# A change to a kernel

A Trainium2 kernel in raw Bass. Each change is traced through the code before it is run; then its result is given, and at the end why.

## The inputs

From the reference program:

~~~python
kernel_name = 'mk_perceiver_d1_seqx_r2_9a9650'
~~~

The reference program's inputs, by name, type and shape:

~~~text
x: float32 [16, 64, 512]
ctx_768: float32 [16, 1601, 384]
L0_xattn_ln1_g: float32 [512]
L0_xattn_ln1_b: float32 [512]
L0_xattn_ln2_g: float32 [384]
L0_xattn_ln2_b: float32 [384]
L0_xattn_Wq: float32 [512, 512]
L0_xattn_bq: float32 [512]
L0_xattn_Wk: float32 [384, 512]
L0_xattn_bk: float32 [512]
L0_xattn_Wv: float32 [384, 512]
L0_xattn_bv: float32 [512]
L0_xattn_Wo: float32 [512, 512]
L0_xattn_bo: float32 [512]
L0_attn_Wq: float32 [512, 512]
L0_attn_bq: float32 [512]
L0_attn_Wk: float32 [512, 512]
L0_attn_bk: float32 [512]
L0_attn_Wv: float32 [512, 512]
L0_attn_bv: float32 [512]
L0_attn_Wo: float32 [512, 512]
L0_attn_bo: float32 [512]
L0_attn_rel_emb: float32 [1023, 32]
L0_ffn_W1: float32 [2048, 512]
L0_ffn_b1: float32 [2048]
L0_ffn_W2: float32 [512, 2048]
L0_ffn_b2: float32 [512]
~~~

## The kernel

This version passes the check below. Parts that the changes do not touch are left out, as marked.

~~~python
from contextlib import ExitStack
import concourse.bass as bass
from concourse import mybir
F32 = mybir.dt.float32
F16 = mybir.dt.float16
BF16 = mybir.dt.bfloat16
ALU = mybir.AluOpType
ACT = mybir.ActivationFunctionType
AX = mybir.AxisListType
P = 128
def build_program(nc, A, out):
    B, L, D = A["x"].shape
    _, S, DC = A["ctx_768"].shape
    E = A["L0_xattn_Wq"].shape[1]
    ROWS = B * L
    NT = ROWS // P
    KD, KC, KE = D // P, DC // P, E // P
    FT = S // P
    TAIL = S - FT * P
    NJ = FT + 1
    NP = B // 2
    CH = 4
    NCH = (NJ + CH - 1) // CH
    NL = (NJ + 1) // 2
    LEAD = 6
    STATS_AT = [0, 2, 2, 2, 2, 2, 3]
# ... lines 27 to 33 stand in the diff
    ctx = ExitStack()
    with ctx:
        def sb(name, shape, dt=F32):
            return ctx.enter_context(nc.sbuf_tensor(name, shape, dt))
        def sem(name):
            return ctx.enter_context(nc.semaphore(name))
        bank = [ctx.enter_context(nc.psum_tensor(f"bank{i}", [P, 512], F32)) for i in range(2)]
        s_ps = ctx.enter_context(nc.psum_tensor("s_ps", [P, 2048], F32))
        scores_ps = [s_ps[:, 0:1024], s_ps[:, 1024:2048]]
        u_ps = ctx.enter_context(nc.psum_tensor("u_ps", [P, 512], F32))
# ... lines 44 to 57 stand in the diff
        vec = sb("vec", [P, NVEC])
        vec_s = sb("vec_s", [P, NVEC])
# ... lines 60 to 70 left out
        area = sb("area", [P, AREA // 4])
        def carve(at, shape, dt=F32):
            size = 1
            for n in shape[1:]:
                size *= n
            size *= mybir.dt.size(dt)
            assert at % 4 == 0 and at + size <= AREA, (at, size)
            v = area[0:shape[0], at // 4:(at + size + 3) // 4]
            v = v if dt == F32 else v.bitcast(dt)
            if len(shape) > 2:
                letters = "abcde"[:len(shape) - 1]
                v = v.rearrange(f"p ({' '.join(letters)}) -> p {' '.join(letters)}", **{l: n for l, n in zip(letters[1:], shape[2:])})
            return v, at + (size + 3) // 4 * 4
        at = 0
        wq, at = carve(at, [P, KD, E])
        wk, at = carve(at, [P, KC, E])
        wqT, at = carve(at, [P, KE, D])
        wkT, at = carve(at, [P, KE, DC + 1])
        wqk, at = carve(at, [P, KD, DC + 1])
        xwo, _ = carve(0, [P, KE, D])
# ... lines 91 to 97 stand in the diff
        ln_ve, ln_at = carve(ln_at, [P, NT])
# ... lines 99 to 116 stand in the diff
        small, at = carve(at, [P, 80])
        DENSE_BIG = at
        WPIECE = 4 * F // 4
        wsum_raw, _ = carve(0, [P, 4, WPIECE])
        def pair(shape, dt=F32):
            nonlocal at
            v0, at = carve(at, shape, dt)
            v1, at = carve(at, shape, dt)
            return [v0, v1]
        a_sb, at = carve(at, [P, KC, ROWS])
        raw = pair([P, 2, NJ, DC])
        y, free = carve(at - 2 * NJ * DC * 4, [P, NT, D])
        padded, free = carve(free, [P, KC + KD + KE, 32])
# ... lines 130 to 132 left out
        yw, _ = carve(at - 2 * KC * CH * P * 4, [P, D])
        pb, at = carve(at, [P, NK])
# ... lines 135 to 140 left out
        mx, at = carve(at, [P, NCH])
        mone, at = carve(at, [P, 1])
        mq, at = carve(at, [P, 1])
        ebias, at = carve(at, [P, 1])
        zs, at = carve(at, [P, 3])
        zt, at = carve(at, [P, 1])
        rz, at = carve(at, [P, 2])
        pT = yT_all[:, KC, :].rearrange("p (s k) -> p s k", k=P)
        NSLOT = ROWS // P
        at = 0
        awq, at = carve(at, [P, KD, D])
        awk, at = carve(at, [P, KD, D])
        awv, at = carve(at, [P, KD, D])
        awo, at = carve(at, [P, KD, D])
        cnat, at = carve(at, [P, DC])
        assert at <= DENSE_KEPT
# ... lines 157 to 162 stand in the diff
        yT, at = carve(at, [P, KD, P])
        q2T, at = carve(at, [P, KD, P])
        k2T, at = carve(at, [P, KD, P])
# ... lines 166 to 172 stand in the diff
        ctxT, at = carve(at, [P, KD, P])
# ... lines 174 to 191 stand in the diff
        WSUM, WSCALE, WTHR, WNTHR, BMAX, FS, FINV, BEXP = 56, 28, 30, 32, 39, 40, 41, 42
        ksc = sm(48, KD)
        skew = nc.dram_tensor("skew", (P, H * REL), F32, kind="Internal").ap()
        ws, wr, ww = bank[0], bank[1], max_ps
# ... lines 196 to 202 stand in the diff
                    "xvo_taken padding_zeroed vectors_padded part_rows_ps part_rows_out").split()
        names += ("key_stats_done key_moments_done negmu_ready var_ready rstd_ready key_normed key_normed_v key_turned "
# ... lines 205 to 212 stand in the diff
        names += ("q_ps q_taken k_ps k_taken v_ps v_taken relative_ps relative_taken skew_stored skew_loaded").split()
# ... lines 214 to 222 left out
        wraw_loaded = [sem(f"wraw_loaded{i}") for i in range(4)]
# ... lines 224 to 233 stand in the diff
        PT_USES = [(k, q, g) for k in range(NP + 2) for q, g in ((k - 1, 0), (k - 2, NCH), (k - 1, 1), (k - 1, 2), (k - 1, 3))
# ... lines 235 to 250 stand in the diff
        def stat_at(u, j):
# ... lines 252 to 270 left out
        @block.sync
# ... lines 272 to 279 stand in the diff
                b = p % 2
                for u in range(2):
                    if 2 * k < FT:
                        full = ctx_in[2 * p + u, 0:FT * P, :].rearrange("(p j) d -> p j d", j=FT)
                        sp.dma_start(raw[b][:, u, 2 * k:2 * k + 2, :], full[:, 2 * k:2 * k + 2, :]).then_inc(raw_loaded[b][k], 16)
                    else:
                        sp.dma_start(raw[b][0:TAIL, u, FT, :], ctx_in[2 * p + u, FT * P:S, :]).then_inc(raw_loaded[b][k], 16)
            def load_next(p, k):
                sp.wait_ge(s["tile_weighted"], NJ * (p - 2) + min(2 * k + 2, NJ))
# ... lines 289 to 296 stand in the diff
            for k in range(NL):
                load_pair(1, k)
            def load_for_sum(i):
                if i >= 4:
                    sp.wait_ge(s["wsum_done"], 2 * (i - 3))
                src = w_piece(i)
                sp.dma_start(wsum_raw[:, i % 4, :].rearrange("p (c e) -> p c e", c=src.shape[1]), src).then_inc(wsum_loaded[i % 4], 16)
            sp.wait_ge(s["a_ready"], 2 * KC)
# ... lines 305 to 313 stand in the diff
                for k in range(NL):
                    load_next(p, k)
                    if p in (4, 5) and k in (2, 5):
                        load_for_sum(2 * p - 4 + (k - 2) // 3)
# ... lines 318 to 336 stand in the diff
                sp.dma_start(skew, gs.rearrange("p h r -> p (h r)")).then_inc(s["skew_stored"], 16)
            def skew_load(t):
                sp.wait_ge(s["skew_stored"], 16 * (t + 1))
                for v in range(2):
                    src = bass.AP(tensor=skew.tensor, offset=v * L * H * REL + L - 1, ap=[[H * REL - 1, L], [REL, H], [1, L]])
                    sp.dma_start(rsk[v * L:(v + 1) * L, :, :], src).then_inc(s["skew_loaded"], 16)
            def store(t):
                wait_alone(sp, s["out_ready"], t + 1)
                sp.dma_start(out_rows[rows(t), :], ot).then_inc(s["stored"], 16)
            def dense(t, proj, att, ffn):
# ... lines 347 to 355 stand in the diff
            sp.wait_ge(s["stored"], 16 * NT)
        @block.gpsimd
        def _(pool):
            pool.memset(ones_f[:, :], 1.0).then_inc(s["consts_ready"], 1)
            pool.memset(minus_half[:, :], -0.5).then_inc(s["consts_ready"], 1)
            pool.wait_ge(s["consts_ready"], 2)
            pool.affine_select(out=ident_f[:, :], in_=ones_f[:, :], compare_op=ALU.is_equal, fill=0.0, base=0,
                               pattern=[[-1, P]], channel_multiplier=1).then_inc(s["ident_ready"], 1)
# ... lines 364 to 368 left out
            def rstd(p, g):
                b, n = p % 2, 4 if g < NB - 1 else 2
                sl = slice(4 * g, 4 * g + n)
                pool.wait_ge(s["var_ready"], NB * p + g + 1)
                pool.tensor_tensor(rs[b][:, sl], ve[b][:, sl], minus_half[:, 0:n], ALU.pow).then_inc(s["rstd_ready"], 1)
                pool.wait_ge(s["negmu_ready"], NB * p + g + 1)
                pool.wait_ge(s["rstd_ready"], NB * p + g + 1)
            def norm(p, j, u):
# ... lines 377 to 384 stand in the diff
                    pool.wait_ge(s["xvo_taken"], WO_OUT + XVO_ROW)
# ... lines 386 to 403 left out
            def dense(t, proj, att, ffn):
                if proj:
                    pw(VE1, RS1, t, "ln1_var", "ln1_rstd")
                if att:
                    pool.wait_ge(s["ln2_var"], t)
                    pool.tensor_tensor(ln2_r[:, t - 1:t], sm(VE2), minus_half[:, 0:1], ALU.pow).then_inc(s["ln2_rstd"], 1)
                if ffn:
                    pool.wait_ge(s["att_out_taken"], t - LF + 1)
                    at_least(pool, s["out_ready"], t - LF)
                    pool.tensor_tensor(xb2, tile(t - LF), fb2, ALU.add).then_inc(s["residual2_ready"], 1)
# ... lines 414 to 442 stand in the diff
                    act.wait_ge(s["xT_ready"], t + 1)
                    act.copy(yT_all[:, :, t * P:(t + 1) * P], xb3[t % 3][:, :].rearrange("p (c r) -> p c r", c=KD)).then_inc(s["yT_out"], 1)
            def xvo_out(i, src):
                act.wait_ge(s["xvo_ps"], i + 1)
# ... lines 447 to 454 stand in the diff
                else:
# ... lines 456 to 462 stand in the diff
            def magnitude(i, half):
                if half == 0:
                    act.wait_ge(wsum_loaded[i % 4], 16 * (i // 4 + 1))
                part = wsum_raw[:, i % 4, half * WPIECE // 2:(half + 1) * WPIECE // 2]
                act.activation(part, part, ACT.Abs, bias=0.0, scale=1.0, accum_out=sm(WSUM + 2 * i + half)).then_inc(s["wsum_done"], 1)
# ... lines 468 to 477 left out
            def exps(q, part):
                act.wait_ge(s["exp_bias_ready"], q + 1)
                src, sl = ((s_ps[:, 0:CH * P], slice(0, CH * P)), (max_ps[:, 0:TAIL], slice(FT * P, NK)),
# ... lines 481 to 487 left out
                at_least(act, s["tile_weighted"], before)
# ... lines 489 to 538 left out
            def k_out(t):
# ... lines 540 to 542 left out
                for m in range(KD):
                    act.activation(k2T[:, m, :], ww[:, m * P:(m + 1) * P], ACT.Identity, bias=ksc[:, m:m + 1],
                                   scale=DH ** -0.5).then_inc(s["k_taken"], 1)
            def g_out(t):
                act.wait_ge(s["relative_ps"], t + 1)
                at_least(act, s["skew_stored"], 16 * t)
                for h in (2, 3, 0, 1):
                    act.copy(gs[:, KD * h:KD * (h + 1), :].rearrange("p a b -> p (a b)"), hbank[h]).then_inc(s["relative_taken"], 1)
            def z_out(t):
# ... lines 552 to 612 stand in the diff
            ins.then_inc(s["part_rows_ps"], 1)
# ... lines 614 to 616 left out
            def sum_parts(dst, i, m, n):
                pe.wait_ge(s["part_rows_out"], i + 1)
                for e in range(n):
                    ins = pe.matmul(dst[:, e:e + 1], part_rows[0:m, i, e * P:(e + 1) * P], ones_f[0:m, 0:1], start=True, stop=True)
# ... lines 621 to 626 stand in the diff
                    ins = pe.matmul(tb[c][:, 0:DC + 1], wqT[:, e, c * P:(c + 1) * P], wkT[:, e, :], start=(e == 0), stop=(e == KE - 1))
                ins.then_inc(s["query_weights_ps"], 1)
# ... lines 629 to 644 left out
            def fold(h, m, dst):
                if m == 0:
                    pe.wait_ge(s["yT_out"], NT // 2 * (h + 1))
                    pe.wait_ge(s["query_weights_out"], OUT_C)
                for c in range(KD):
                    ins = pe.matmul(dst[:, :], wqk[:, c, m * P:(m + 1) * P], yT_all[:, c, h * 512:(h + 1) * 512], start=(c == 0), stop=(c == KD - 1))
# ... lines 651 to 663 stand in the diff
                    for e in range(KE):
                        ins = pe.matmul(dst[:, :], wvT[:, e, m * P:(m + 1) * P], xwo[:, e, :], start=(e == 0), stop=(e == KE - 1))
# ... lines 666 to 669 left out
            def extra(j):
                kind, i = EXTRA[j]
                dst = (u_ps, max_ps)[j % 2]
# ... lines 673 to 709 left out
            def scores(p, ch):
# ... lines 711 to 738 left out
            def weighted(q, j):
# ... lines 740 to 742 left out
                if j % CH == 0:
                    pe.wait_ge(s["pt_taken"], PT_COUNT[q, j // CH] + 1)
                for u in range(2):
                    ins = pe.matmul(u_ps[u * L:(u + 1) * L, 0:DC], pT[0:m, j % NSLOT, u * L:(u + 1) * L], raw[b][0:m, u, j, :],
                                    start=(j == 0), stop=(j == NJ - 1))
# ... lines 748 to 763 stand in the diff
                pe.wait_ge(s["context_scaled"], r + 1)
# ... lines 765 to 767 left out
            for p in range(NP + 2):
                q, r = p - 1, p - 2
                for b in range(NB):
# ... lines 771 to 793 left out
                    if p < NP and b == NB - 1:
# ... lines 795 to 811 stand in the diff
                    ins = pe.matmul(ws[:, :], cT[:, c, rows(t)], xwvo[:, c, :], start=(c == 0), stop=(c == KC - 1))
                ins.then_inc(s["xattn_ps"], 1)
# ... lines 814 to 819 stand in the diff
                    for v in range(2):
                        for h in range(HC):
# ... lines 822 to 836 left out
            def att_turn(t):
# ... lines 838 to 843 left out
            def y_turn(t):
                pe.wait_ge(s["y_ready"], t + 1)
                for c in range(KD):
                    ins = pe.transpose(ws[:, c * P:(c + 1) * P], yn[:, c * P:(c + 1) * P], ident_f[:, :])
                ins.then_inc(s["y_turned"], 1)
# ... lines 849 to 855 stand in the diff
                for f in range(KF // 4 * quarters[0], KF // 4 * (quarters[-1] + 1)):
# ... lines 857 to 860 left out
            def att_values(t):
# ... lines 862 to 879 left out
            def att_o(t):
                pe.wait_ge(s["values_taken"], t + 1)
                for c in range(KD):
                    ins = pe.matmul(ws[:, :], ctxT[:, c, :], awo[:, c, :], start=(c == 0), stop=(c == KD - 1))
# ... lines 884 to 889 stand in the diff
                    for h in range(HC):
# ... lines 891 to 893 left out
            def values(t):
# ... lines 895 to 906 left out
                ins.then_inc(s["z_turned"], 1)
# ... lines 908 to 960 stand in the diff
            def stats(w):
                p, j = w // NJ, w % NJ
                b, m = p % 2, P if j < FT else TAIL
                if w == 0:
                    dve.wait_ge(s["padding_set"], 2)
# ... lines 966 to 973 left out
                if j % 2 or j == NJ - 1:
                    g = j // 2
                    sl = slice(4 * g, 4 * g + (4 if g < NB - 1 else 2))
# ... lines 977 to 989 stand in the diff
                src = (x_sb, y)[i]
                half = range(NT // 2 * h, NT // 2 * (h + 1))
                for t in half:
# ... lines 993 to 996 left out
                    dve.bn_stats(ln_st[:, t, :], src[:, t, :]).then_inc(s["ln_stat"], 1)
# ... lines 998 to 1002 left out
            def row_norm(i, h):
                src = (x_sb, y)[i]
# ... lines 1005 to 1020 left out
                dve.tensor_scalar(a_sb[:, c, h * 512:(h + 1) * 512], src[:, :], u_const[:, c:c + 1], cols("xattn_ln2_g", c), ALU.add,
                                  ALU.mult).then_inc(s["a_ready"], 1)
# ... lines 1023 to 1056 left out
            def context(r):
                dve.wait_ge(s["tile_weighted"], NJ * (r + 1))
                dve.wait_ge(s["reciprocal_ready"], r + 1)
                at_least(dve, s["pt_turned"], PT_COUNT[r - 1, NCH] + 1 if r >= 1 else 0)
                dve.tensor_scalar(cnat, u_ps[:, 0:DC], rz[:, r % 2:r % 2 + 1], None, ALU.mult).then_inc(s["context_scaled"], 1)
            chain = [0]
            def link(ins):
                chain[0] += 1
# ... lines 1065 to 1072 stand in the diff
                dve.tensor_reduce(small[0:1, 45:46], max_ps[0:1, 2 * P:3 * P], AX.X, ALU.max).then_inc(s["b1_max_step"], 1)
                dve.wait_ge(s["b1_max_step"], 2)
                dve.tensor_scalar(ksc[:, :], vec[:, VEC["attn_bk"][0]:VEC["attn_bk"][0] + KD], DH ** -0.5, None, ALU.mult).then_inc(s["b1_step"], 1)
                link(dve.tensor_scalar(sm(WTHR, 2), sm(WSCALE, 2), 1.0 / (F * D), 1e-8, ALU.mult, ALU.max))
                dve.tensor_scalar(sm(WNTHR, 2), sm(WTHR, 2), -0.5, None, ALU.mult).then_inc(s["wthr_ready"], 1)
                dve.wait_ge(s["wthr_ready"], 1)
# ... lines 1079 to 1090 stand in the diff
                for b in range(NB):
                    if 0 <= q < NP and b == 0:
# ... lines 1093 to 1107 left out
                    if 0 <= r and b == 1:
# ... lines 1109 to 1126 stand in the diff
                dve.bn_stats(sm(stat, 6), src).then_inc(s[a], 1)
                wait_alone(dve, s[a], t + 1)
                dve.bn_aggr(sm(mvc, 2), sm(stat, 6)).then_inc(s[b], 1)
                dve.wait_ge(s[b], t + 1)
                dve.tensor_scalar(sm(vec_), sm(mvc + 1), EPS, None, ALU.add).then_inc(s[c_], 1)
                dve.wait_ge(s[d_], t + 1)
                dve.tensor_scalar(dst, src, sm(mvc), sm(rsc), ALU.subtract, ALU.mult).then_inc(s[e_], 1)
# ... lines 1134 to 1136 left out
                dve.tensor_scalar(ssb.rearrange("p (h c) b -> p h (c b)", h=HC), s_ps[:, :].rearrange("p (h n) -> p h n", h=HC)[:, :, 0:KD * L], 1e5, -1e5, ALU.min, ALU.max).then_inc(s["clip_done"], 1)
# ... lines 1138 to 1146 left out
                dve.tensor_reduce(rows16[:, 1, :], psb, AX.X, ALU.add).then_inc(s["rowsum_done"], 1)
# ... lines 1148 to 1199 left out
            def result(t):
# ... lines 1201 to 1203 left out
                dve.scalar_tensor_tensor(out=ot, in0=u_ps[:, :], scalar=sm(FINV), in1=xb2, op0=ALU.mult, op1=ALU.add).then_inc(s["out_ready"], 1)
            def dense(t, proj, att, ffn):
                if ffn:
                    z_low(t - LF)
# ... lines 1208 to 1233 stand in the diff
                    z_norm(t + 1 - LF)
# ... lines 1235 to 1237 left out
def kernel(**inputs):
    import numpy as _np
# ... lines 1240 to 1248 stand in the diff
    out = nc.dram_tensor("out_dram", inputs["x"].shape, _mybir.dt.float32, kind="ExternalOutput").ap()
    build_program(nc, args, out)
    return _run(nc, [arrays], core_ids=[0]).results[0]["out_dram"]
~~~

## The check

Each version is built for the chip and then run in the instruction-level simulator with its race detector on. The run must end, and the outputs must be finite and agree with the reference within bounds. A version can fail by a data race, a semaphore race, a deadlock, NaN or inf, wrong values, a read of memory that it has not written, or a refusal by the build. The simulator fills memory that was never written with NaN and refuses most reads of bytes that still belong to an earlier tile.

## Change 1, to the kernel above

~~~diff
--- before.py
+++ after.py
@@ -27,7 +27,7 @@
     NB = (NJ + 1) // 2
     NK = FT * P + TAIL
     WARM = 20
-    LF = 8
+    LF = 2
     SMALL_AT = 6
     SCALE = float(E) ** -0.5
     EPS = 1e-5
@@ -44,14 +44,13 @@
         max_ps = ctx.enter_context(nc.psum_tensor("max_ps", [P, 512], F32))
         ones_f = sb("ones_f", [P, P])
         ident_f = sb("ident_f", [P, P])
-        ident_h = sb("ident_h", [P, P], F16)
         minus_half = sb("minus_half", [P, 16])
         x_sb = sb("x_sb", [P, NT, D])
         VEC = {}
         rows = 0
         for key, n in (("xattn_ln1_g", KD), ("xattn_ln1_b", KD), ("xattn_bq", KE), ("xattn_bk", KE),
                        ("xattn_ln2_g", KC), ("xattn_ln2_b", KC), ("xattn_bv", KE), ("attn_bq", KD),
-                       ("attn_bk", KD), ("ffn_b1", A["L0_ffn_b1"].shape[0] // P)):
+                       ("attn_bk", KD), ("ffn_b1", A["L0_ffn_W1_turned"].shape[1] // P)):
             VEC[key] = (rows, n)
             rows += n
         NVEC = rows
@@ -91,7 +90,6 @@
         xwv, _ = carve(KD * E * 4, [P, KC, E])
         wvT, _ = carve((KD + KC) * E * 4, [P, KE, DC])
         DENSE_KEPT = at
-        vec_rows, _ = carve(at, [NVEC, P])
         xwvo, at = carve(at, [P, KC, D])
         ln_st, ln_at = carve(at, [P, NT, 6])
         ln_mv, ln_at = carve(ln_at, [P, NT, 2])
@@ -99,18 +97,16 @@
         ln_r, ln_at = carve(ln_at, [P, NT])
         abv, _ = carve(at, [P, D])
         xvo_bias, at = carve(at, [P, D])
-        F = A["L0_ffn_b1"].shape[0]
+        F = A["L0_ffn_W1_turned"].shape[1]
         KF = F // P
-        H = D // A["L0_attn_rel_emb"].shape[1]
+        H = D // A["L0_attn_rel_emb_turned"].shape[0]
         DH = D // H
         HC = P // DH
         HP = H // 2
         REL = 2 * L
-        MAXP = (A["L0_attn_rel_emb"].shape[0] + 1) // 2
+        MAXP = (A["L0_attn_rel_emb_turned"].shape[1] + 1) // 2
         rows16, _ = carve(at, [P, 5, H])
-        rel_rows, at = carve(at, [REL, HC, DH])
         relT, at = carve(at, [P, REL])
-        anti_f, at = carve(at, [P, P])
         xbo, at = carve(at, [P, D])
         abo, at = carve(at, [P, D])
         fb2, at = carve(at, [P, D])
@@ -157,6 +153,7 @@
         at = DENSE_BIG
         w1T, at = carve(at, [P, KD, F], F16)
         w2T, at = carve(at, [P, KF, D], F16)
+        wraw = pair([P, WPIECE])
         ln2_mv, at = carve(at, [P, NT, 2])
         ln2_r, at = carve(at, [P, NT])
         yn, at = carve(at, [P, D])
@@ -166,7 +163,6 @@
         v2, at = carve(at, [P, 2, D // 2])
         gs, at = carve(at, [P, H, REL])
         rsk, at = carve(at, [P, H, L])
-        early_wraw = [carve(at + i * WPIECE * 4, [P, WPIECE])[0] for i in range(2)]
         ssb, at = carve(at, [P, H, L])
         psb, at = carve(at, [P, H, L])
         ptT, at = carve(at, [P, HP, P])
@@ -174,18 +170,14 @@
         zn, at = carve(at, [P, D])
         zh, at = carve(at, [P, KD, P], F16)
         zl, at = carve(at, [P, KD, P], F16)
-        wneg, _ = carve(at, [P, WPIECE], F16)
-        wter = [carve(at + (i + 1) * WPIECE * 2, [P, WPIECE], F16)[0] for i in range(3)]
+        xb2, at = carve(at, [P, D])
+        xc, at = carve(at, [P, D])
+        wraw += [carve(at + i * WPIECE * 4, [P, WPIECE])[0] for i in range(2)]
         gf, at = carve(at, [P, KF, P])
         gh, at = carve(at, [P, KF, P], F16)
         gl, at = carve(at, [P, KF, P], F16)
-        xb2, at = carve(at, [P, D])
-        ot, at = carve(at, [P, D])
-        xc, at = carve(at, [P, D])
-        wraw = [None, None]
-        for i in range(2):
-            wraw[i], at = carve(at, [P, WPIECE])
-        wraw += early_wraw
+        ot, _ = carve(at, [P, D])
+        wneg, at = carve(at, [P, WPIECE], F16)
         def sm(a, n=1):
             return small[:, a:a + n]
         STAT1, MV1, VE1, RS1, STAT2, MV2, VE2, RS2 = 0, 6, 8, 9, 10, 16, 18, 19
@@ -196,7 +188,7 @@
         hbank = [s_ps[:, 512 * i:512 * (i + 1)] for i in range(HC)]
         gbank = [scores_ps[1][:, 0:512], scores_ps[1][:, 512:1024]]
         names = []
-        names += ("consts_ready ident_ready padding_set vec_loaded vec_turned vec_ready wq_loaded "
+        names += ("consts_ready ident_ready padding_set vec_loaded vec_ready wq_loaded wqT_loaded wkT_loaded "
                     "wk_loaded xvo_loaded").split()
         names += ("ln_stat ln_aggr ln_var ln_rstd ln_done xT_ready yT_out").split()
         names += ("query_weights_ps query_weights_out crow_ps cq_products cq_sums cq_ready folded_ps a_ready xvo_ps "
@@ -205,8 +197,8 @@
                     "turned_copied").split()
         names += ("chunk_scored chunk_max pair_max max_shifted exp_bias_ready exp_done sums_added reciprocal_ready "
                     "pt_turned pt_taken tile_weighted context_scaled").split()
-        names += ("dense_loaded rows_loaded abv_loaded zeros_done anti_ready small_ps b1_step b1_max_step "
-                    "small_step small_done wsum_done wthr_ready neg_done ternary_done turned_w_ps turned_w_taken "
+        names += ("dense_loaded rows_loaded abv_loaded zeros_done small_ps b1_step b1_max_step "
+                    "small_step wsum_done wthr_ready neg_done ternary_done "
                     "x_biased").split()
         names += ("xattn_ps xattn_taken residual_ready ln1_stats ln1_moments ln1_var ln1_rstd "
                     "y_ready y_turned yT_taken").split()
@@ -224,10 +216,10 @@
         ctx_in = A["ctx_768"]
         tb = [s_ps[:, 512 * i:512 * (i + 1)] for i in range(4)]
         xb3 = [bank[0], bank[1], max_ps]
-        OUT_S = 3 * KE
+        OUT_S = KE
         OUT_T = OUT_S + KE
         OUT_C = OUT_T + KD + 2
-        XVO_TURNED, XVO_ROW = KE, KE + KC + 1
+        XVO_TURNED, XVO_ROW = 0, KC + 1
         WO_OUT = KE
         EXTRA = {j: ("fold", j) for j in range(KC)}
         EXTRA |= {KC + i: ("xvo", i) for i in range(XVO_ROW + 1)}
@@ -235,16 +227,13 @@
                    if 0 <= q < NP]
         PT_COUNT = {(q, g): i for i, (k, q, g) in enumerate(PT_USES)}
         FBANK = [wr, ww, wr, ww]
-        TURN_AT = [{"q": [0], "k": [1], "relative": [2, 3], "values": [4, 5], "att_o": [6, 7]},
-                   {}, {"scores": [8], "xattn_o": [9], "y_turn": [10], "q": [11],
-                             "att_values": [12, 13], "att_o": [14, 15]}]
-        W_BUF = [2, 3, 0, 1, 0, 1, 0, 1]
-        W_BEFORE = {4: 2, 5: 3, 6: 4, 7: 5}
+        W_BUF = [0, 1, 2, 3, 0, 1, 0, 1]
+        W_AFTER = {4: 0, 5: 1, 6: 4, 7: 5}
         NW = 8
         def w_piece(i):
             if i < NW // 2:
-                return A["L0_ffn_W1"].rearrange("(c p) e -> p c e", p=P)[:, 4 * i:4 * i + 4, :]
-            return A["L0_ffn_W2"].rearrange("(c p) e -> p c e", p=P)[:, i - 4:i - 3, :]
+                return A["L0_ffn_W1_turned"].rearrange("(c p) e -> p c e", p=P)[:, i:i + 1, :]
+            return A["L0_ffn_W2_turned"].rearrange("(c p) e -> p c e", p=P)[:, 4 * i - 16:4 * i - 12, :]
         def at_least(eng, semaphore, value):
             if not (isinstance(value, int) and value <= 0):
                 eng.wait_ge(semaphore, value)
@@ -272,8 +261,9 @@
         def _(sp):
             sp.dma_start(wk[:, :, :], A["L0_xattn_Wk"].rearrange("(c p) e -> p c e", p=P)).then_inc(s["wk_loaded"], 16)
             sp.dma_start(wq[:, :, :], A["L0_xattn_Wq"].rearrange("(c p) e -> p c e", p=P)).then_inc(s["wq_loaded"], 16)
-            for key, (r, n) in VEC.items():
-                sp.dma_start(vec_rows[r:r + n, :], A["L0_" + key].rearrange("(c p) -> c p", p=P)).then_inc(s["vec_loaded"], 16)
+            sp.dma_start(vec[:, :], A["columns"]).then_inc(s["vec_loaded"], 16)
+            sp.dma_start(wkT[:, :, 0:DC], A["L0_xattn_Wk_turned"].rearrange("(c p) d -> p c d", p=P)).then_inc(s["wkT_loaded"], 16)
+            sp.dma_start(wqT[:, :, :], A["L0_xattn_Wq_turned"].rearrange("(c p) d -> p c d", p=P)).then_inc(s["wqT_loaded"], 16)
             for t in range(NT):
                 sp.dma_start(x_sb[:, t, :], A["x"].rearrange("b l d -> (b l) d")[t * P:(t + 1) * P, :]).then_inc(x_loaded[t // (NT // 2)], 16)
             def load_pair(p, k):
@@ -289,8 +279,9 @@
                 load_pair(p, k)
             for k in range(NL):
                 load_pair(0, k)
-            sp.wait_ge(s["query_weights_ps"], 2 * KE + KD + 4)
+            sp.wait_ge(s["query_weights_ps"], KD + 4)
             sp.dma_start(xwv, A["L0_xattn_Wv"].rearrange("(c p) e -> p c e", p=P)).then_inc(s["xvo_loaded"], 16)
+            sp.dma_start(wvT, A["L0_xattn_Wv_turned"].rearrange("(c p) d -> p c d", p=P)).then_inc(s["xvo_loaded"], 16)
             sp.dma_start(xwo, A["L0_xattn_Wo"].rearrange("(c p) e -> p c e", p=P)).then_inc(s["xvo_loaded"], 16)
             sp.wait_ge(s["xT_ready"], NT)
             sp.wait_ge(s["cq_sums"], NT)
@@ -305,9 +296,9 @@
             sp.wait_ge(s["xvo_ps"], XVO_ROW + 1)
             for i in range(4):
                 load_for_sum(i)
-            first_rel = MAXP - 1 - L
+            first_rel = MAXP - L
             for h in range(HC):
-                sp.dma_start(rel_rows[:, h, :], A["L0_attn_rel_emb"][first_rel:first_rel + REL, :]).then_inc(s["rows_loaded"], 16)
+                sp.dma_start(relT[h * DH:(h + 1) * DH, :], A["L0_attn_rel_emb_turned"][:, first_rel:first_rel + REL]).then_inc(s["rows_loaded"], 16)
             for dst, key in ((xbo, "xattn_bo"), (abo, "attn_bo"), (fb2, "ffn_b2")):
                 sp.dma_start(dst, A["L0_" + key].partition_broadcast(P)).then_inc(s["rows_loaded"], 16)
             for p in range(2, NP):
@@ -318,19 +309,24 @@
             sp.wait_ge(s["wsum_done"], 2 * NW)
             for dst, key in ((awq, "attn_Wq"), (awk, "attn_Wk"), (awv, "attn_Wv"), (awo, "attn_Wo")):
                 sp.dma_start(dst, A["L0_" + key].rearrange("(c p) e -> p c e", p=P)).then_inc(s["dense_loaded"], 16)
-            sp.wait_ge(s["pt_taken"], len(PT_USES))
             def load_w(i):
-                if i in W_BEFORE:
-                    sp.wait_ge(s["ternary_done"], W_BEFORE[i] + 1)
+                if i in W_AFTER:
+                    sp.wait_ge(s["ternary_done"], W_AFTER[i] + 1)
                 src = w_piece(i)
                 sp.dma_start(wraw[W_BUF[i]].rearrange("p (c e) -> p c e", c=src.shape[1]), src).then_inc(wraw_loaded[W_BUF[i]], 16)
-            for i in range(4):
-                load_w(i)
+            sp.wait_ge(s["tile_weighted"], NJ * (NP - 1))
+            load_w(0)
+            load_w(1)
+            sp.wait_ge(s["chunk_scored"], NCH * NP)
+            load_w(2)
+            load_w(3)
             sp.wait_ge(s["x_biased"], 1)
             for o in range(2):
                 half = A["L0_attn_bv"].rearrange("(c o n) -> o c n", o=2, n=P)[o]
                 sp.dma_start(abv[o * L:(o + 1) * L, 0:D // 2].rearrange("p (c n) -> p c n", n=P),
                              half.partition_broadcast(L)).then_inc(s["abv_loaded"], 16)
+            load_w(4)
+            load_w(5)
             def skew_store(t):
                 at_least(sp, s["radd_done"], t)
                 sp.wait_ge(s["relative_taken"], HC * (t + 1))
@@ -347,9 +343,9 @@
                 if proj:
                     skew_store(t)
                     skew_load(t)
-                if t < 2:
-                    for i in range(4 + 2 * t, 6 + 2 * t):
-                        load_w(i)
+                if t == 0:
+                    load_w(6)
+                    load_w(7)
                 if ffn:
                     store(t - LF)
             run_dense(sp, dense)
@@ -377,8 +373,6 @@
                 b, i, m = p % 2, stat_at(u, j), P if j < FT else TAIL
                 pool.tensor_scalar(raw[b][0:m, u, j, :], raw[b][0:m, u, j, :], negmu[b][0:m, i:i + 1], rs[b][0:m, i:i + 1],
                                    ALU.add, ALU.mult).then_inc(s["key_normed"], 1)
-            pool.affine_select(out=anti_f[:, :], in_=ones_f[:, :], compare_op=ALU.is_equal, fill=0.0, base=-(P - 1),
-                               pattern=[[1, P]], channel_multiplier=1).then_inc(s["anti_ready"], 1)
             def with_bias(p):
                 if p == 2:
                     pool.wait_ge(s["rows_loaded"], 16 * (HC + 3))
@@ -414,29 +408,21 @@
             run_dense(pool, dense)
         @block.scalar
         def _(act):
-            act.wait_ge(s["ident_ready"], 1)
-            act.copy(ident_h[:, :], ident_f[:, :]).then_inc(s["ident_ready"], 1)
-            for e in range(KE):
-                act.wait_ge(s["query_weights_ps"], e + 1)
-                act.copy(wkT[:, e, 0:DC], tb[e][:, 0:DC]).then_inc(s["query_weights_out"], 1)
-            for e in range(KE):
-                act.wait_ge(s["query_weights_ps"], KE + e + 1)
-                act.copy(wqT[:, e, :], tb[e]).then_inc(s["query_weights_out"], 1)
             def row_parts(i):
                 act.wait_ge(s["part_rows_ps"], i + 1)
                 src, m, n = ((u_ps, KC * 32, E), (max_ps, P, E), (u_ps, P, DC + 1))[i]
                 act.copy(part_rows[0:m, i, 0:n], src[0:m, 0:n]).then_inc(s["part_rows_out"], 1)
-            act.wait_ge(s["vec_ready"], 2)
+            act.wait_ge(s["vec_ready"], 1)
             row_parts(0)
             row_parts(1)
-            act.wait_ge(s["query_weights_ps"], 2 * KE + 1)
+            act.wait_ge(s["query_weights_ps"], 1)
             for e in range(KE):
                 act.activation(wkT[:, e, DC:DC + 1], bank[0][:, e:e + 1], ACT.Identity, bias=col("xattn_bk", e), scale=1.0).then_inc(s["query_weights_out"], 1)
-            act.wait_ge(s["query_weights_ps"], 2 * KE + 2)
+            act.wait_ge(s["query_weights_ps"], 2)
             for e in range(KE):
                 act.activation(padded[:, KC + KD + e, 0:1], bank[1][:, e:e + 1], ACT.Identity, bias=col("xattn_bq", e), scale=1.0).then_inc(s["query_weights_out"], 1)
             for c in range(KD):
-                act.wait_ge(s["query_weights_ps"], 2 * KE + 3 + c)
+                act.wait_ge(s["query_weights_ps"], 3 + c)
                 act.activation(wqk[:, c, :], tb[c][:, 0:DC + 1], ACT.Identity, bias=0.0, scale=col("xattn_ln1_g", c)).then_inc(s["query_weights_out"], 1)
             def rows_out(h):
                 for t in range(NT // 2 * h, NT // 2 * (h + 1)):
@@ -447,8 +433,6 @@
                 if i == 0:
                     for e in range(KE):
                         act.activation(sv_vec[:, e:e + 1], src[:, e:e + 1], ACT.Identity, bias=col("xattn_bv", e), scale=1.0).then_inc(s["xvo_taken"], 1)
-                elif i <= XVO_TURNED:
-                    act.copy(wvT[:, i - 1, :], src[:, 0:DC]).then_inc(s["xvo_taken"], 1)
                 elif i < XVO_ROW:
                     m = i - XVO_TURNED - 1
                     act.activation(xwvo[:, m, :], src[:, :], ACT.Identity, bias=0.0, scale=col("xattn_ln2_g", m)).then_inc(s["xvo_taken"], 1)
@@ -456,7 +440,7 @@
                     act.copy(xvo_bias, src[:, :]).then_inc(s["xvo_taken"], 1)
             row_parts(2)
             rows_out(0)
-            act.wait_ge(s["query_weights_ps"], 2 * KE + KD + 4)
+            act.wait_ge(s["query_weights_ps"], KD + 4)
             act.copy(u_const[:, :], u_ps[:, 8:8 + KC]).then_inc(s["query_weights_out"], 1)
             act.copy(c_const[:, :], u_ps[:, 16:17]).then_inc(s["query_weights_out"], 1)
             rows_out(1)
@@ -552,61 +536,30 @@
                 act.wait_ge(s["z_turned"], t + 1)
                 at_least(act, s["hidden_ps"], 4 * t)
                 act.copy(zh.rearrange("p a b -> p (a b)"), ww[:, :]).then_inc(s["z_high_ready"], 1)
-            def turned_out(t, place):
-                if t >= len(TURN_AT):
-                    return
-                for g in TURN_AT[t].get(place, []):
-                    act.wait_ge(s["turned_w_ps"], g + 1)
-                    i, half = g // 2, g % 2
-                    src = u_ps[:, :].bitcast(F16)
-                    if i < NW // 2:
-                        act.copy(w1T[:, 2 * half:2 * half + 2, 4 * i * P:4 * (i + 1) * P], src.rearrange("p (o f) -> p o f", o=2)).then_inc(s["turned_w_taken"], 1)
-                    else:
-                        act.copy(w2T[:, 8 * half:8 * half + 8, (i - 4) * P:(i - 3) * P], src.rearrange("p (f o) -> p f o", f=8)).then_inc(s["turned_w_taken"], 1)
             def dense(t, proj, att, ffn):
-                turned_out(t, "scores")
-                turned_out(t, "xattn_o")
                 if ffn:
                     z_out(t - LF)
                     gelus(t - LF, range(3))
                 if proj:
                     yT_out(t)
-                turned_out(t, "y_turn")
                 if ffn:
                     gelus(t - LF, [3])
                 if att:
                     row_exp(t - 1)
                 if proj:
                     q_out(t)
-                    turned_out(t, "q")
                     k_out(t)
-                    turned_out(t, "k")
                     g_out(t)
-                turned_out(t, "relative")
                 if att:
                     pt_out(t - 1)
-                for place in ("att_turn", "values", "att_values", "att_o"):
-                    turned_out(t, place)
             run_dense(act, dense)
         @block.tensor
         def _(pe):
-            pe.wait_ge(s["ident_ready"], 2)
+            pe.wait_ge(s["ident_ready"], 1)
             for i in range(WARM):
                 pe.transpose(u_ps[:, i % 4 * P:(i % 4 + 1) * P], ident_f[:, :], ident_f[:, :])
             pe.wait_ge(s["wk_loaded"], 16)
-            for e in range(KE):
-                for c in range(KC):
-                    ins = pe.transpose(tb[e][:, c * P:(c + 1) * P], wk[:, c, e * P:(e + 1) * P], ident_f[:, :])
-                ins.then_inc(s["query_weights_ps"], 1)
             pe.wait_ge(s["wq_loaded"], 16)
-            for e in range(KE):
-                pe.wait_ge(s["query_weights_out"], e + 1)
-                for c in range(KD):
-                    ins = pe.transpose(tb[e][:, c * P:(c + 1) * P], wq[:, c, e * P:(e + 1) * P], ident_f[:, :])
-                ins.then_inc(s["query_weights_ps"], 1)
-            pe.wait_ge(s["vec_loaded"], 16 * len(VEC))
-            pe.transpose(max_ps[:, 0:NVEC], vec_rows[:, :], ident_f[0:NVEC, 0:NVEC]).then_inc(s["vec_turned"], 1)
-            pe.wait_ge(s["vec_ready"], 2)
             pe.wait_ge(s["vectors_padded"], 2)
             for c in range(KC):
                 ins = pe.matmul(u_ps[32 * c:32 * (c + 1), 0:E], padded[:, c, :], wk[:, c, :], start=True, stop=True)
@@ -621,6 +574,8 @@
                 ins.then_inc(s["query_weights_ps"], 1)
             sum_parts(bank[0], 0, KC * 32, KE)
             sum_parts(bank[1], 1, P, KE)
+            pe.wait_ge(s["wkT_loaded"], 16)
+            pe.wait_ge(s["wqT_loaded"], 16)
             pe.wait_ge(s["query_weights_out"], OUT_S)
             for c in range(KD):
                 for e in range(KE):
@@ -651,13 +606,10 @@
                 ins.then_inc(s["folded_ps"], 1)
             def xvo(i, dst):
                 if i == 0:
-                    pe.wait_ge(s["xvo_loaded"], 32)
+                    pe.wait_ge(s["xvo_loaded"], 48)
                     for e in range(KE):
                         for c in range(KC):
                             ins = pe.matmul(dst[:, e:e + 1], xwv[:, c, e * P:(e + 1) * P], col("xattn_ln2_b", c), start=(c == 0), stop=(c == KC - 1))
-                elif i <= XVO_TURNED:
-                    for c in range(KC):
-                        ins = pe.transpose(dst[:, c * P:(c + 1) * P], xwv[:, c, (i - 1) * P:i * P], ident_f[:, :])
                 elif i < XVO_ROW:
                     m = i - XVO_TURNED - 1
                     pe.wait_ge(s["xvo_taken"], WO_OUT + XVO_TURNED)
@@ -748,16 +700,12 @@
                 ins.then_inc(s["tile_weighted"], 1)
             def small_sums(q):
                 pe.wait_ge(s["pt_taken"], PT_COUNT[q, 1] + 1)
-                pe.wait_ge(s["anti_ready"], 1)
-                pe.wait_ge(s["rows_loaded"], 16 * (HC + 3))
-                pe.matmul(max_ps[:, 0:REL], rel_rows.rearrange("r h d -> r (h d)"), anti_f[:, :], start=True, stop=True).then_inc(s["small_ps"], 1)
                 pe.wait_ge(s["wsum_done"], 2 * NW)
                 pe.matmul(max_ps[:, REL:REL + 2 * NW], ones_f[:, :], sm(WSUM, 2 * NW), start=True, stop=True).then_inc(s["small_ps"], 1)
                 pe.wait_ge(s["b1_step"], 1)
                 pe.transpose(max_ps[0:1, 2 * P:3 * P], sm(BMAX), ident_f[:, :]).then_inc(s["small_ps"], 1)
             def spread_b1():
                 pe.wait_ge(s["b1_step"], 2)
-                pe.wait_ge(s["small_done"], 1)
                 pe.matmul(max_ps[:, 3 * P:3 * P + 2], ones_f[0:1, :], small[0:1, 44:46], start=True, stop=True).then_inc(s["small_ps"], 1)
             def turn_context(r):
                 pe.wait_ge(s["pt_taken"], PT_COUNT[r, NCH])
@@ -795,17 +743,6 @@
                         scores(p, NCH - 1)
             pe.wait_ge(s["pt_taken"], len(PT_USES))
             pe.wait_ge(s["dense_loaded"], 16 * 4)
-            def turn_w(t, place):
-                if t >= len(TURN_AT):
-                    return
-                for g in TURN_AT[t].get(place, []):
-                    i, half = g // 2, g % 2
-                    pe.wait_ge(s["ternary_done"], i + 1)
-                    at_least(pe, s["turned_w_taken"], g)
-                    for b in range(8):
-                        at = (b % 4) * D + (2 * half + b // 4) * P if i < NW // 2 else (8 * half + b) * P
-                        ins = pe.transpose(u_ps[:, b * P // 2:(b + 1) * P // 2].bitcast(F16), wter[i % 3][:, at:at + P], ident_h[:, :])
-                    ins.then_inc(s["turned_w_ps"], 1)
             def xattn_o(t):
                 at_least(pe, s["att_out_taken"], t - 1)
                 for c in range(KC):
@@ -814,6 +751,7 @@
             def att_scores(t):
                 pe.wait_ge(s["k_taken"], KD * (t + 1))
                 pe.wait_ge(s["q_taken"], KD * (t + 1))
+                pe.wait_ge(s["relative_taken"], HC * (t + 1))
                 at_least(pe, s["values_taken"], t)
                 at_least(pe, s["probs_taken"], 2 * t)
                 for c in range(KD):
@@ -849,7 +787,7 @@
             def ffn_out(t, quarters):
                 half = quarters[0] // 2
                 if t == 0:
-                    pe.wait_ge(s["turned_w_taken"], 2 * NW)
+                    pe.wait_ge(s["ternary_done"], NW)
                 pe.wait_ge(s["gelu_low_ready%d" % half], t + 1)
                 if quarters[0] == 0:
                     at_least(pe, s["out_ready"], t)
@@ -884,6 +822,8 @@
                 ins.then_inc(s["att_out_ps"], 1)
             def relative(t):
                 pe.wait_ge(s["q_taken"], KD * (t + 1))
+                if t == 0:
+                    pe.wait_ge(s["rows_loaded"], 16 * (HC + 3))
                 at_least(pe, s["clip_done"], t)
                 at_least(pe, s["probs_taken"], 2 * (t - 1))
                 for c in range(KD):
@@ -908,53 +848,43 @@
             def dense(t, proj, att, ffn):
                 if att:
                     att_scores(t - 1)
-                turn_w(t, "scores")
                 if ffn:
                     z_turn(t - LF)
                 if proj:
                     xattn_o(t)
-                turn_w(t, "xattn_o")
                 if ffn:
                     if t == LF:
-                        pe.wait_ge(s["turned_w_taken"], NW)
+                        pe.wait_ge(s["ternary_done"], NW // 2)
                     ffn_in(t - LF, range(3))
                 if proj:
                     pe.wait_ge(s["xattn_taken"], t + 1)
                     y_turn(t)
-                turn_w(t, "y_turn")
                 if ffn:
                     ffn_in(t - LF, [3])
                 if proj:
                     at_least(pe, s["v_taken"], t)
                     q_or_k(t, wr, awq, "q_ps", ffn)
-                    turn_w(t, "q")
                     q_or_k(t, ww, awk, "k_ps", ffn)
-                    turn_w(t, "k")
                 if ffn:
                     ffn_out(t - LF, [0, 1])
                 if proj and not ffn:
                     values(t)
                 if proj:
                     relative(t)
-                turn_w(t, "relative")
                 if att:
                     if proj:
                         pe.wait_ge(s["relative_taken"], HC * t + 2)
                     att_turn(t - 1)
-                turn_w(t, "att_turn")
                 if proj and ffn:
                     values(t)
-                turn_w(t, "values")
                 if att:
                     att_values(t - 1)
-                turn_w(t, "att_values")
                 if ffn:
                     ffn_out(t - LF, [2])
                 if att:
                     att_o(t - 1)
                 if ffn:
                     ffn_out(t - LF, [3])
-                turn_w(t, "att_o")
             run_dense(pe, dense)
         @block.vector
         def _(dve):
@@ -977,13 +907,12 @@
                     dve.wait_ge(s["key_moments_done"], 2 * (w + 1))
                     dve.tensor_scalar(ve[b][:, sl], mv[b][:, sl, 1], EPS, None, ALU.add).then_inc(s["var_ready"], 1)
                     dve.tensor_scalar(negmu[b][:, sl], mv[b][:, sl, 0], -1.0, None, ALU.mult).then_inc(s["negmu_ready"], 1)
-            dve.wait_ge(s["vec_turned"], 1)
-            dve.tensor_copy(vec[:, :], max_ps[:, 0:NVEC]).then_inc(s["vec_ready"], 1)
-            dve.tensor_scalar(vec_s[:, :], max_ps[:, 0:NVEC], SCALE, None, ALU.mult).then_inc(s["vec_ready"], 1)
+            dve.wait_ge(s["vec_loaded"], 16)
+            dve.tensor_scalar(vec_s[:, :], vec[:, :], SCALE, None, ALU.mult).then_inc(s["vec_ready"], 1)
             dve.wait_ge(s["padding_zeroed"], 1)
             for at, key in ((0, "xattn_ln2_b"), (KC, "xattn_ln1_b")):
                 row, n = VEC[key]
-                dve.tensor_copy(padded[:, at:at + n, 0], max_ps[:, row:row + n]).then_inc(s["vectors_padded"], 1)
+                dve.tensor_copy(padded[:, at:at + n, 0], vec[:, row:row + n]).then_inc(s["vectors_padded"], 1)
             for u in range(2):
                 dve.memset(mv[u][:, :, :], 1.0).then_inc(s["padding_set"], 1)
             def row_stats(i, h):
@@ -1065,8 +994,7 @@
                 ins.then_inc(s["small_step"], 1)
                 dve.wait_ge(s["small_step"], chain[0])
             def small_values():
-                dve.wait_ge(s["small_ps"], 3)
-                dve.tensor_copy(relT, max_ps[:, 0:REL]).then_inc(s["small_done"], 1)
+                dve.wait_ge(s["small_ps"], 2)
                 for w in range(2):
                     link(dve.tensor_reduce(sm(WSCALE + w), max_ps[:, REL + NW * w:REL + NW * (w + 1)], AX.X, ALU.add))
                 dve.tensor_reduce(small[0:1, 44:45], max_ps[0:1, 2 * P:3 * P], AX.X, ALU.max).then_inc(s["b1_max_step"], 1)
@@ -1079,12 +1007,21 @@
                 dve.tensor_scalar(sm(WTHR, 2), sm(WTHR, 2), 0.5, None, ALU.mult).then_inc(s["wthr_ready"], 1)
             def scale_of_hidden():
                 INT = mybir.dt.int32
-                dve.wait_ge(s["small_ps"], 4)
+                dve.wait_ge(s["small_ps"], 3)
                 link(dve.tensor_scalar(sm(BEXP), max_ps[:, 3 * P:3 * P + 1], float(D), None, ALU.add))
                 link(dve.tensor_scalar(sm(BEXP).bitcast(INT), sm(BEXP).bitcast(INT), 0x7F800000, None, ALU.bitwise_and))
                 link(dve.tensor_scalar(sm(FS).bitcast(INT), sm(BEXP).bitcast(INT), -1.0, float((127 + 14 + 127) << 23), ALU.mult, ALU.add))
                 link(dve.tensor_scalar(sm(FINV).bitcast(INT), sm(BEXP).bitcast(INT), 1.0, float(-(14 << 23)), ALU.mult, ALU.add))
             dve.tensor_reduce(sm(BMAX), vec[:, VEC["ffn_b1"][0]:VEC["ffn_b1"][0] + KF], AX.X, ALU.max, apply_absolute_value=True).then_inc(s["b1_step"], 1)
+            def ternary(i):
+                dve.wait_ge(s["wthr_ready"], 2)
+                dve.wait_ge(wraw_loaded[W_BUF[i]], 16 * (W_BUF[:i + 1].count(W_BUF[i])))
+                at_least(dve, s["ternary_done"], i)
+                dve.tensor_scalar(wneg, wraw[W_BUF[i]], sm(WNTHR + i // 4), None, ALU.is_lt).then_inc(s["neg_done"], 1)
+                dve.wait_ge(s["neg_done"], i + 1)
+                dst = w1T[:, i, :] if i < NW // 2 else w2T[:, 4 * i - 16:4 * i - 12, :].rearrange("p c e -> p (c e)")
+                dve.scalar_tensor_tensor(out=dst, in0=wraw[W_BUF[i]], scalar=sm(WTHR + i // 4), in1=wneg, op0=ALU.is_gt,
+                                         op1=ALU.subtract).then_inc(s["ternary_done"], 1)
             own_norm(0, 0)
             for p in range(NP + 2):
                 q, r = p - 1, p - 2
@@ -1109,18 +1046,11 @@
                         context(r)
                     if 0 <= q < NP and b == 2:
                         reciprocal(q)
+                    if p == NP and b >= NB - 2:
+                        ternary(b - NB + 2)
                     pn, g = (p, b + 1) if b < NB - 1 else (p + 1, 0)
                     if pn < NP and g < NB - 1:
                         own_norm(pn, g)
-            def ternary(i):
-                dve.wait_ge(s["wthr_ready"], 2)
-                dve.wait_ge(wraw_loaded[W_BUF[i]], 16 * (W_BUF[:i + 1].count(W_BUF[i])))
-                at_least(dve, s["ternary_done"], i)
-                dve.tensor_scalar(wneg, wraw[W_BUF[i]], sm(WNTHR + i // 4), None, ALU.is_lt).then_inc(s["neg_done"], 1)
-                dve.wait_ge(s["neg_done"], i + 1)
-                at_least(dve, s["turned_w_ps"], 2 * (i - 2))
-                dve.scalar_tensor_tensor(out=wter[i % 3], in0=wraw[W_BUF[i]], scalar=sm(WTHR + i // 4), in1=wneg, op0=ALU.is_gt,
-                                         op1=ALU.subtract).then_inc(s["ternary_done"], 1)
             dve.wait_ge(s["pt_taken"], len(PT_USES))
             def layer_norm(t, src, dst, stat, mvc, vec_, rsc, names):
                 a, b, c_, d_, e_ = names
@@ -1208,26 +1138,26 @@
                 if proj:
                     x1(t)
                 if t == 0:
-                    ternary(0)
+                    ternary(2)
                 if att:
                     softmax_a(t - 1)
-                if t < 3:
-                    ternary((1, 4, 6)[t])
+                if t < 2:
+                    ternary((3, 6)[t])
                 if ffn:
                     gelu_parts(t - LF, 0)
                     gelu_parts(t - LF, 1)
                 if att:
                     softmax_b(t - 1)
                     ctx_out(t - 1)
-                if t in (1, 2):
-                    ternary(2 * t + 3)
+                if t == 1:
+                    ternary(7)
                 if t == 0:
                     dve.wait_ge(s["abv_loaded"], 32)
                 if proj:
                     v_out(t)
                 if t == 0:
-                    ternary(2)
-                    ternary(3)
+                    ternary(4)
+                    ternary(5)
                 if att:
                     x2(t - 1)
                 if 0 <= t + 1 - LF < NT:
@@ -1240,9 +1170,20 @@
     import concourse.bacc as _bacc
     from concourse import mybir as _mybir
     from concourse.bass_utils import run_bass_kernel_spmd as _run
+    def turned(a):
+        return _np.ascontiguousarray(_np.asarray(a).T)
+    given = {name: _np.asarray(a) for name, a in inputs.items()}
+    laid = {name: given[name] for name in ("x", "ctx_768", "L0_xattn_Wq", "L0_xattn_Wk", "L0_xattn_Wv", "L0_xattn_Wo", "L0_xattn_bo",
+                                           "L0_attn_Wq", "L0_attn_Wk", "L0_attn_Wv", "L0_attn_Wo", "L0_attn_bv", "L0_attn_bo", "L0_ffn_b2")}
+    for name in ("L0_xattn_Wq", "L0_xattn_Wk", "L0_xattn_Wv", "L0_ffn_W1", "L0_ffn_W2"):
+        laid[name + "_turned"] = turned(given[name])
+    laid["L0_attn_rel_emb_turned"] = turned(given["L0_attn_rel_emb"][::-1])
+    laid["columns"] = turned(_np.concatenate([given["L0_" + name].reshape(-1, P) for name in
+                                              ("xattn_ln1_g", "xattn_ln1_b", "xattn_bq", "xattn_bk", "xattn_ln2_g", "xattn_ln2_b",
+                                               "xattn_bv", "attn_bq", "attn_bk", "ffn_b1")]))
     nc = _bacc.Bacc("TRN2", target_bir_lowering=False, num_devices=1)
     arrays, args = {}, {}
-    for name, a in inputs.items():
+    for name, a in laid.items():
         a = _np.ascontiguousarray(a)
         arrays[f"in_{name}_dram"] = a
         args[name] = nc.dram_tensor(f"in_{name}_dram", a.shape, _mybir.dt.from_np(a.dtype), kind="ExternalInput").ap()
~~~

### Trace

1. Hunks in order.
   - `LF` 8→2.
   - `ident_h`, `vec_rows`, `rel_rows` and `anti_f` go. `rows16` and `relT` keep their lines, and sizes come from the turned inputs.
   - `wraw` becomes a pair after `w2T`, plus two slots over `gf`/`gh`/`gl`. `wneg` lies over `ot`, `xb2`/`xc` move earlier, and `wter` goes.
   - Semaphore names change. `OUT_S`, `XVO_TURNED`, `XVO_ROW`, `W_BUF` and `W_AFTER` change.
   - Sync: DMAs of `vec`, `wkT`, `wqT`, `wvT` and `relT`; new `load_w` order and waits.
   - Pool: `anti_f` goes.
   - Scalar and tensor: all weight turns go; waits are renumbered.
   - Vector: `vec_s` and `padded` read `vec`; `relT` is no longer copied; `ternary` writes `w1T`/`w2T`, with two calls inside the pair loop.
   - Host: turned arrays and `columns`.

2. Vectors. `sp.dma_start(vec[:, :], A["columns"])` adds 16 and DVE waits `vec_loaded` 16. `vec_s` is the only `vec_ready` increment, and ACT waits 1. The PE's dropped wait is covered by `vectors_padded` 2, which DVE raises after its own `vec_loaded` wait. The concatenation order equals the order of `VEC`. This closes.

3. Counts for the query weights. ACT now makes KE increments before the PE's `OUT_S` = KE. `query_weights_ps` runs 1, 2, then KD more and two after those, and every old threshold drops by exactly 2·KE. The PE waits `wkT_loaded` and `wqT_loaded` before the `wqk` products. The DMA into `wkT[:, :, 0:DC]` and ACT's write of column DC are disjoint. `wvT` lies on `wqT`, and its load waits KD + 4, after the PE's products from `wqT`. This closes.

4. `xvo`. `XVO_TURNED` = 0 and `XVO_ROW` = KC + 1. i = 0 waits 48, matching three DMAs; i = 1..KC gives m = 0..KC-1; the last is the row. `xvo_taken` totals KE + KC + 1, which equals `WO_OUT + XVO_ROW`, Pool's wait. The counts agree.

5. Sizes. Bank slices and loops give D = 512, L = 64, REL = 128, HC = 4, H = 16, F = 2048, NT = 8. `yT_all[:, KC, :]` beside KD = 4 suggests KC = 3. From `DENSE_BIG`, `w1T` is bytes 0..16384, `w2T` ..32768, `wraw[0]` ..40960 and `wraw[1]` ..49152. With NJ = 13, `a_sb` ends at 12288, `raw[0]` at 52224 and `raw[1]` at 92160. The first two loads wait `NJ * (NP - 1)` tiles, so the users of `raw[0]` up to q = 6 are done.

6. Do `wraw[2]`, `wraw[3]` and `wneg` meet live bytes? They span about 94304..114784, past `raw[1]`. What stands there depends on lines 130 to 132 (buffers before `pb`), which are left out. The wait `NCH * NP` on `chunk_scored` fits score operands there, but the extent cannot be formed, so this remains open and unused.

7. `ternary` order. Pieces 0 and 1 run at p = NP, then 2, 3, 4, 5 at t = 0, and 6, 7 at t = 1. Piece 4 reuses slot 0 after `ternary_done` 1, piece 6 after 5 and piece 7 after 6. Thresholds `16 * count` give 16, 32, 48 for slot 0. At t = 0 sync waits `relative_taken`, which needs no ternary beyond pieces 0 and 1, before load 6, so there is no cycle. The first `ffn_in` waits 4 pieces, so `gf` is written only after slots 2 and 3 are consumed. The first `ffn_out` waits 8, so `ot` follows the last `wneg`. This closes.

8. The carves around the removed rows. The new code reads
   `rows16, _ = carve(at, [P, 5, H])` followed directly by `relT, at = carve(at, [P, REL])`.
   The first discards its end, so both start at the same `at`. `rows16` covers 5·16·4 = 320 bytes and `relT` 512. Before the change, `rel_rows, at = carve(at, ...)` stood between, with HC·DH·4 = 512 bytes, so `rows16` lay over `rel_rows` and `relT` began 512 bytes on. Now `rows16` lies over columns 0..79 of `relT`.

9. Are both live together? `relT` is filled once by four DMAs counted in `rows_loaded`, and `relative(t)` is the `proj` stage for t = 0..7, consuming the relative table at every t; only its t = 0 call waits for the load. Its operand line is left out, but no other consumer of the table is left, and `relative_ps` feeds `gs`. `rows16` is written on every softmax: `dve.tensor_reduce(rows16[:, 1, :], psb, AX.X, ALU.add)` writes bytes 64..128, columns 16..31 of `relT`. So the table is damaged after the first softmax and never reloaded.

10. Is that write ordered with the PE's reads? Take dense step 1. DVE runs `softmax_a(0)`, `ternary(6)`, then the softmax with the row sum of tile 0. The row sum needs `psb`, which ACT's `row_exp(0)` produces. ACT issues that before `q_out(1)`, whose `q_taken` frees `relative(1)`. The waits of `relative(1)` are `q_taken` KD·2, `clip_done` 1 and, with a non-positive threshold, nothing on `probs_taken` at t = 1. `clip_done` precedes the exponent and hence the row sum. None of these names `rowsum_done`.

11. In the other direction, could the row sum wait for `relative(1)`? Its producer `row_exp(0)` precedes `q_out(1)` on ACT, so waiting on its completion says nothing of the later matmul. The lines just before the reduce are left out. A wait there for `relative_ps` or `relative_taken` of the next tile would have had no purpose when `rows16` was separate. The Trainium skill's architecture page says engines run in parallel and synchronise only through semaphores, so a PE read and a DVE write of the same SBUF bytes stand unordered.

12. Could an order make it harmless? If the row sum comes first, `relative(1)` multiplies sums into columns 16..31 of the table. If later, tile 2 does so. The values would be wrong either way, but the unordered access at tile 1 comes earlier than any output comparison.

13. Remaining places. `small_ps` is now 1 and 2 in `small_sums` and 3 in `spread_b1`, matching the waits 2 and 3. The reversed embedding with `first_rel = MAXP - L` selects the same 128 rows in reverse order: old rows MAXP-1-L onward reversed start at 2·MAXP-1-(MAXP-1-L)-128 = MAXP-L. This closes.

14. Weighing. The counts and slot reuse hold; step 6 is undecided. The fault that the printed lines establish is `rows16` over `relT`, with DVE's row sum against the PE's `relative` read. The race detector would be expected to report this pair before any final comparison; failing that, wrong values would follow.

Verdict before the run: it fails with a data race (chance of passing: 5 in 100).

### Result

The version failed with a data race.

~~~text
RaceCondition: Single-core race (core 0)
READ(area) without proper synchronization with prior op WRITE(area) which is DVE instruction #781, but this READ is only synchronized with DVE instructions through #778.
Prior Instruction I-8057 : DVE TensorReduce wait:S[rowexp_done]>=1 out=[dt.float32@area_set+10776:[[44528, 128], [1, 16]]] in=[dt.float32@area_set+31472:[[44528, 128], [64, 16], [1, 64]]] op=AluOpType.add axis=AxisListType.X  update:S[rowsum_done]++1
Current Instruction I-4100 :  PE Matmult wait:S[clip_done]>=1 out=[dt.float32@s_ps_set:[[2048, 128], [1, 128]]] in=[dt.float32@area_set+10760:[[44528, 32], [1, 128]], dt.float32@area_set+25840:[[44528, 32], [1, 128]]] start_tensor_calc=True stop_tensor_calc=True tile_size=(32, 128) tile_position=(0, 0) 
~~~

## Trying a fix

Steps 8 to 10 found this fault. The PE read is `relT`, starting at element 10760. The DVE row sum, #781, writes `rows16[:, 1, :]` at 10776, H = 16 further on, while the PE covers DVE only through #778. `rows16` needs bytes of its own, so its line must advance `at`.

~~~diff
--- before.py
+++ after.py
@@ -106,5 +106,5 @@
         REL = 2 * L
         MAXP = (A["L0_attn_rel_emb_turned"].shape[1] + 1) // 2
-        rows16, _ = carve(at, [P, 5, H])
+        rows16, at = carve(at, [P, 5, H])
         relT, at = carve(at, [P, REL])
         xbo, at = carve(at, [P, D])
~~~

`rows16` ends where `relT` begins, so softmax no longer touches the table. Later carves move up 320 bytes but stay 704 below their old base. The printed dense layout ends near byte 165120, under 44528 * 4 = 178112. Relative overlaps stay as they were. The remaining risk is a hidden fault after the first softmax, among the reused weight slots or in values; the run got past the earliest loads without a report. Chance of passing: 88 in 100.

The patched version passed the check.

The run confirms that giving `rows16` bytes of its own removes the reported race, and that no further fault showed in the simulator; the patched version was not run on a chip. The patch cures the fault and adds no wait. It gives up only the overlay of `rows16` on the start of `relT`, 320 bytes, and keeps the rest of change 1. A wait alone would not mend it: `relT` is loaded once and every later tile reads it, so the sums must not be written over it at all.

## Why change 1 failed

Before the change, `rel_rows` stood between `rows16` and `relT`. `rows16` lay over `rel_rows`, which was read only in `small_sums`, and its 512 bytes kept the softmax sums off `relT`. Deleting that carve removed the protection.

The rule, from the Trainium skill's architecture page, is that engines synchronise only through semaphores and unsynchronised access to the same memory is a real hazard. A chip would be harmed: either order leaves sums in the table for a later tile (not run).

The trace in hindsight. The forecast of a data race was right. Steps 8 to 10 decided it and hold. Step 11 leaned on left-out lines when it called a wait there purposeless. The message settles this: it reports the reduce as the prior operation and the matmul as the current one, so the reduce did not wait for that matmul. Step 9 could not see the operand line; the message shows `relT` as the operand. Step 6 was left open over lines 130 to 132. The patched version keeps those overlaps and passed, which closes that doubt for the simulator only.

To carry over. When a change deletes a carve that followed an overlay with a discarded end (`x, _ = carve(at, ...)`), check which buffer now lies under the overlay and whether its contents are still needed when the overlay is written.
